# A change to a kernel

A Trainium2 kernel in raw Bass for eight cores. Each change is traced through the code before it is run; then its result is given, and at the end why.

## The inputs

From the reference program:

~~~python
kernel_name = 'mk_seq_preln_d1_jaxref_2048_480d27'
~~~

The reference program's inputs, by name, type and shape, before any split over the cores:

~~~text
L0_attn_u: float32 [1, 8192, 2048]
L0_attn_A_factors: float32 [8, 2, 2]
L0_attn_W_b_rank: float32 [2048, 64]
L0_attn_W_b_state: float32 [64, 256]
L0_attn_W_c_rank: float32 [256, 64]
L0_attn_W_c_model: float32 [64, 2048]
L0_attn_D_vec: float32 [2048]
L0_ffn_gate_w: int32 [8192, 2048]
L0_ffn_gate_scale: float32 [8192]
L0_ffn_up_w: int32 [8192, 2048]
L0_ffn_up_scale: float32 [8192]
L0_ffn_down_w: int32 [2048, 8192]
L0_ffn_down_scale: float32 [2048]
~~~

## The kernel

This version passes the check below. Parts that the changes do not touch are left out, as marked.

~~~python
import numpy as np
import concourse.bass as bass
import concourse.mybir as mybir
from concourse.bass_utils import run_bass_kernel_spmd
from contextlib import ExitStack
F32 = mybir.dt.float32
BF16 = mybir.dt.bfloat16
F16 = mybir.dt.float16
U8 = mybir.dt.uint8
AF = mybir.ActivationFunctionType
ALU = mybir.AluOpType
NCORE = 8
T = 1024
H = 512
KC = 16
D = 2048
NG = 4
NP = 8
UG = 3 * NP
NU = NG * UG
WB = NP * 128
NX = 8
NR = 3
NW = 3
EPS = 1e-5
def build_nc():
    nc = bass.Bass("TRN2", target_bir_lowering=False)
    u_in = nc.dram_tensor("u_in", [D, T], F32, kind="ExternalInput")
    w_d = nc.dram_tensor("w_d", [NU, 128, 4 * WB], U8, kind="ExternalInput")
    wbr_d = nc.dram_tensor("wbr_d", [128, KC * 64], F32, kind="ExternalInput")
    wcmt_d = nc.dram_tensor("wcmt_d", [128, KC * 64], F32, kind="ExternalInput")
    wbs_d = nc.dram_tensor("wbs_d", [64, 256], F32, kind="ExternalInput")
    wcr_d = nc.dram_tensor("wcr_d", [128, 128], F32, kind="ExternalInput")
    wcm_d = nc.dram_tensor("wcm_d", [64, D], F32, kind="ExternalInput")
    dv_d = nc.dram_tensor("dv_d", [128, KC], F32, kind="ExternalInput")
    dvr_d = nc.dram_tensor("dvr_d", [1, D], F32, kind="ExternalInput")
    af_d = nc.dram_tensor("af_d", [1, 32], F32, kind="ExternalInput")
    gsc_d = nc.dram_tensor("gsc_d", [128, 64], F32, kind="ExternalInput")
    usc_d = nc.dram_tensor("usc_d", [128, 64], F32, kind="ExternalInput")
    dsc_d = nc.dram_tensor("dsc_d", [128, KC], F32, kind="ExternalInput")
    out_d = nc.dram_tensor("out_d", [D, T], F32, kind="ExternalOutput")
    ctx = ExitStack()
    sb = lambda name, shape, dt: ctx.enter_context(nc.sbuf_tensor(name, shape, dt))
    sem = lambda name: ctx.enter_context(nc.semaphore(name))
    with nc.sbuf_tensor("xln", [128, KC * T], BF16) as xln:
# ... lines 46 to 48 left out
    sbe = lambda name, shape, dt: early.enter_context(nc.sbuf_tensor(name, shape, dt))
    with nc.sbuf_tensor("xu", [128, 3 * T], F16) as xu:
        pass
    xsq = sbe("xsq", [128, 4 * T], BF16)
    t3c = sbe("t3c", [128, D], BF16)
    rowa = sbe("rowa", [3, T], F32)
    rowc = sbe("rowc", [3, T], F32)
    cf = sbe("cf", [128, 2 * T], F16)
    early.close()
    xt = sb("xt", [128, 3 * NP * H], F16)
# ... lines 59 to 69 left out
    with nc.sbuf_tensor("x_sb", [128, KC * T], F32) as x_sb:
        pass
    hb = sb("hb", [128, 7 * NP * H], BF16)
    sg_sb = sb("sg_sb", [128, 4 * H], F32)
    early = ExitStack()
    with nc.sbuf_tensor("wt_sb", [128, 8 * 128], BF16) as wt_sb:
        pass
    q0_sb = sbe("q0_sb", [64, 256], F32)
    q1_sb = sbe("q1_sb", [64, 256], F32)
    q2_sb = sbe("q2_sb", [64, 256], F32)
    qt_sb = sbe("qt_sb", [128, 128], F32)
    wcr_sb = sbe("wcr_sb", [128, 128], F32)
    onesf = sbe("onesf", [128, 128], F32)
    ident = sbe("ident", [128, 128], F32)
    identb = sbe("identb", [128, 128], BF16)
    identh = sbe("identh", [128, 128], F16)
    wbr_f = sbe("wbr_f", [128, KC * 64], F32)
    wcm_f = sbe("wcm_f", [128, KC * 64], F32)
    wsum = sbe("wsum", [128, 64], F32)
    r2b = sbe("r2b", [128, T], BF16)
    early.close()
    ts0 = sb("ts0", [128, 4 * H], F32)
    ts1 = sb("ts1", [128, 4 * H], F32)
    ts_sb = (ts0, ts1)
# ... lines 94 to 102 left out
    dv_sb = sb("dv_sb", [128, KC], F32)
    dvq = sb("dvq", [128, KC], F32)
    dsum = sb("dsum", [128, 2], F32)
    ndm = sb("ndm", [128, 2], F32)
    st6 = sb("st6", [128, 8 * 6], F32)
    sm = sb("sm", [128, 12 * 8], F32)
    rcol = sb("rcol", [128, 2 * 8], BF16)
    t3x = sb("t3x", [128, T], BF16)
    t3w = sb("t3w", [65, D], BF16)
    zx = sb("zx", [65, T], BF16)
# ... lines 113 to 116 left out
    bank = [ctx.enter_context(nc.psum_tensor(f"bank{i}", [128, T], F32)) for i in range(4)]
    PA, PQ, PX, PS = bank
    Y = (PX, PS)
    PB = ((bank[0][:, 0:H], bank[0][:, H:T], bank[1][:, 0:H], bank[1][:, H:T]),
# ... lines 121 to 123 left out
    wbr_in = sem("wbr_in")
    wcm_in = sem("wcm_in")
    att_in = sem("att_in")
    t3w_in = sem("t3w_in")
    t3c_in = sem("t3c_in")
    scl_in = sem("scl_in")
    raw_in = [sem(f"raw_in{i}") for i in range(NR)]
    ident_set = sem("ident_set")
    idents_cp = sem("idents_cp")
    ones_set = sem("ones_set")
    zero_set = sem("zero_set")
    bfly = sem("bfly")
    wbr_sum = sem("wbr_sum")
    wbr_mm = sem("wbr_mm")
    wbr_cent = sem("wbr_cent")
    wcm_sum = sem("wcm_sum")
    wcm_mm = sem("wcm_mm")
    wcm_cent = sem("wcm_cent")
    wq1_done = sem("wq1_done")
    wdv_done = sem("wdv_done")
    wdv_sum = sem("wdv_sum")
    wdv_mm = sem("wdv_mm")
    wdv_cent = sem("wdv_cent")
    dvc_done = sem("dvc_done")
    dsum_done = sem("dsum_done")
    dsum_mm = sem("dsum_mm")
# ... lines 150 to 154 left out
    qt_mm = sem("qt_mm")
# ... lines 156 to 164 left out
    rowa_cp = sem("rowa_cp")
    rowc_cp = sem("rowc_cp")
    g_mm = sem("g_mm")
    g2_cp = [sem("g2_cp0"), sem("g2_cp1")]
    zx_cp = sem("zx_cp")
# ... lines 170 to 173 left out
    stat = sem("stat")
# ... lines 175 to 179 left out
    wt_done = sem("wt_done")
    r1_mm = sem("r1_mm")
    r1_cp = sem("r1_cp")
    r2_mm = sem("r2_mm")
    r2_cp = sem("r2_cp")
    sx_mm = sem("sx_mm")
    t3x_done = sem("t3x_done")
    cf_done = sem("cf_done")
    xr_done = sem("xr_done")
# ... lines 189 to 230 left out
    def xk(k, lo=0, hi=T):
        return x_sb[:, k * T + lo:k * T + hi]
    def tile8(a):
        return a.rearrange("p (t c) -> p t c", t=8)
    def sm8(i):
        return sm[:, i * 8:(i + 1) * 8]
    def res_chunk(n):
        gr, what, j = unit(n)
        ci = NP * gr + j - 1
        return ci if what == 0 and 0 <= ci < KC else None
    def xlnk(k, lo=0, hi=T):
        return xln[:, k * T + lo:k * T + hi]
    def xhk(k):
        return xh[:, k * T:(k + 1) * T]
    def half(hh):
        return hh * H, (hh + 1) * H
    def unit(n):
        gr, i = divmod(n + 2, UG)
        if i < 2 * NP:
            return gr, i % 2, i // 2
        return gr, 2, i - 2 * NP
    def c11_count(n):
        gr, what, j = unit(n)
        return 2 * NP * gr + (NP if what == 2 else 0) + j
    def pair_tiles(gr, j):
        return 2 * NP * gr + j, 2 * NP * gr + NP + j
    A11, A12, A22, S3, S1, S2, S4 = range(7)
    def wblk(n, b):
        return w_sb[(n + 2) % NW][:, b * WB:(b + 1) * WB]
    def wk(n, b, k):
        return w_sb[(n + 2) % NW][:, b * WB + k * 128:b * WB + (k + 1) * 128]
    B11, T3, B21, B22, T1, T2, T4 = range(7)
    def hk(b, j):
        return hb[:, (b * NP + j) * H:(b * NP + j + 1) * H]
    def xk16(b, k):
        if b < T1:
            o = ((b // 2) * NP + k) * T + (b % 2) * H
            return xh[:, o:o + H]
        o = ((b - T1) * NP + k) * H
        return xt[:, o:o + H]
    def xall(b):
        if b < T1:
            v = xh[:, (b // 2) * NP * T:(b // 2 + 1) * NP * T]
            v = v.rearrange("p (k s) -> p k s", s=T)
            return v[:, :, (b % 2) * H:(b % 2 + 1) * H]
        v = xt[:, (b - T1) * NP * H:(b - T1 + 1) * NP * H]
        return v.rearrange("p (k s) -> p k s", s=H)
    C11, U2, P1, U3 = range(4)
    def ts(n, i):
        return ts_sb[n % 2][:, i * H:(i + 1) * H]
    def sg(i):
        return sg_sb[:, i * H:(i + 1) * H]
    with nc.Block() as blk:
        @blk.sync
        def _(y):
            y.dma_start(wbr_f[:, :], wbr_d[:, :]).then_inc(wbr_in, 16)
            y.dma_start(wcm_f[:, :], wcmt_d[:, :]).then_inc(wcm_in, 16)
            per = KC // NX
            for q in range(NX):
                y.dma_start(x_v[:, per * q:per * (q + 1), :],
                            u_v[:, per * q:per * (q + 1), :]).then_inc(x_in[q], 16)
            for u in range(NR):
                y.dma_start(raw_sb[u][:, :], w_d[u, :, :]).then_inc(raw_in[u], 16)
            for c in range(KC):
                y.wait_ge(x_in[c * NX // KC], 16)
                y.dma_start(out_v[:, c, :], xk(c)).then_inc(x1_st, 16)
            y.dma_start(xs[:, :], u_v[:, 0, :]).then_inc(xs_in, 16)
            for u in range(NR, NU):
                if u < NR + 2:
                    y.wait_ge(conv0, 4 * (u - NR + 1))
                else:
                    y.wait_ge(conv, 2 * (u - NR - 1))
                y.dma_start(raw_sb[u % NR][:, :], w_d[u, :, :]).then_inc(raw_in[u % NR], 16)
                ci = res_chunk(u - 6)
                if ci is not None and ci > 0:
                    y.wait_ge(res_st, 16 * ci)
                    y.dma_start(xs[:, :], u_v[:, ci, :]).then_inc(xs_in, 16)
            y.wait_ge(out_st[1], 32 * 4 * (NG - 1))
            y.wait_ge(h_done, 4 * NP * NG)
            for i in range(2):
                y.dma_start(sg_sb[:, 2 * i * H:2 * (i + 1) * H],
                            out_v[:, (i + 1) * NP - 1, :]).then_inc(last_in[i], 16)
            n = NU - 3
            y.wait_ge(c22_done, n + 1)
            y.dma_start(out_v[:, KC - 1, H:T], sg(3)).then_inc(last_st, 16)
            y.wait_ge(c11_rd, c11_count(n))
            y.dma_start(out_v[:, NP - 1, 0:H], sg(0)).then_inc(last_st, 16)
            y.wait_ge(c21_done, n + 1)
            y.dma_start(out_v[:, KC - 1, 0:H], sg(2)).then_inc(last_st, 16)
            y.wait_ge(c12_done, n + 1)
            y.dma_start(out_v[:, NP - 1, H:T], sg(1)).then_inc(last_st, 16)
            y.wait_ge(last_st, 64)
        @blk.gpsimd
        def _(g):
            g.dma_start(t3w[0:64, :], wcm_d[:, :]).then_inc(t3w_in, 16)
            g.dma_start(t3w[64:65, :], dvr_d[:, :]).then_inc(t3w_in, 16)
            g.dma_start(gs_sb[:, :], gsc_d[:, :]).then_inc(scl_in, 16)
            g.dma_start(us_sb[:, :], usc_d[:, :]).then_inc(scl_in, 16)
            g.dma_start(ds_sb[:, :], dsc_d[:, :]).then_inc(scl_in, 16)
            g.wait_ge(ones_set, 1)
            g.affine_select(ident[:, :], onesf[:, :], pattern=[[1, 128]], base=0,
                            channel_multiplier=-1, compare_op=ALU.is_equal,
                            fill=0.0).then_inc(ident_set, 1)
            g.wait_ge(zero_set, 1)
            g.dma_start(t3c[64:65, :], dvr_d[:, :]).then_inc(t3c_in, 16)
            qs = (q0_sb, q1_sb)
            def butterfly(lvl):
                a, b = 1 << lvl, 128 >> lvl
                def v4(q):
                    return q[:, :].rearrange("p (a i b) -> p a i b", a=a, i=2, b=b)
                def fac(i):
                    col = lvl * 4 + 2 * i
                    f = af_sb[:, col:col + 2].unsqueeze(1).unsqueeze(3)
                    return f.to_broadcast([64, a, 2, b])
                src, dst, tmp = v4(qs[lvl % 2]), v4(qs[(lvl + 1) % 2]), v4(q2_sb)
                if lvl > 0:
                    g.wait_ge(bfly, 3 * lvl)
                g.tensor_mul(dst, src[:, :, 0:1, :].to_broadcast([64, a, 2, b]), fac(0)).then_inc(bfly, 1)
                g.tensor_mul(tmp, src[:, :, 1:2, :].to_broadcast([64, a, 2, b]), fac(1)).then_inc(bfly, 1)
                g.wait_ge(bfly, 3 * lvl + 2)
                g.tensor_add(dst, dst, tmp).then_inc(bfly, 1)
            g.wait_ge(af_in, 32)
            for lvl in range(8):
                butterfly(lvl)
            g.wait_ge(x1_st, 16 * KC)
            for n in range(NU - 3):
                gr, what, c = unit(n)
                ci = res_chunk(n)
                if ci is not None:
                    if c == 0:
                        for i in range(2):
                            g.wait_ge(out_st[i], 32 * 4 * gr)
                    g.wait_ge(res_done, 2 * (ci + 1))
                    g.dma_start(out_v[:, ci, :], xs[:, :], accum_op=ALU.add).then_inc(res_st, 16)
                if what == 2:
                    if c == 0:
                        g.wait_ge(res_st, 16 * min(KC, NP * (gr + 1) - 1))
                    if gr > 0:
                        g.wait_ge(out_st[c % 2], 32 * ((gr - 1) * 4 + c // 2 + 1))
                    g.wait_ge(c11_rd, c11_count(n))
                    g.wait_ge(ds_done, 3 * (gr * NP + c + 1))
                    g.dma_start(out_v[:, c, :], ts_sb[n % 2][:, 0:2 * H],
                                accum_op=ALU.add).then_inc(out_st[c % 2], 16)
                    g.dma_start(out_v[:, NP + c, :], ts_sb[n % 2][:, 2 * H:4 * H],
                                accum_op=ALU.add).then_inc(out_st[c % 2], 16)
            for i in range(2):
                g.wait_ge(out_st[i], 32 * (NG * NP // 2 - i))
        @blk.tensor
        def _(t):
            t.wait_ge(ones_set, 1)
            t.wait_ge(wbr_sum, 1)
            t.matmul(PS[:, 0:64], onesf[:, :], wsum[:, :], start=True, stop=True).then_inc(wbr_mm, 1)
            t.wait_ge(wcm_sum, 1)
            t.matmul(PS[:, H:H + 64], onesf[:, :], wsum[:, :],
                     start=True, stop=True).then_inc(wcm_mm, 1)
            t.wait_ge(dsum_done, 2)
            t.matmul(PS[:, 64:66], onesf[:, :], dsum[:, :], start=True, stop=True).then_inc(dsum_mm, 1)
            t.wait_ge(wdv_sum, 1)
            t.matmul(PS[:, H + 64:H + 128], onesf[:, :], wsum[:, :],
                     start=True, stop=True).then_inc(wdv_mm, 1)
            def t3c_tiles(half_of):
                t.wait_ge(idents_cp, 2)
                t.wait_ge(wq1_done, 1)
                t.wait_ge(ndm_done, 1)
                t.wait_ge(wdv_cent, 1)
                if half_of > 0:
                    t.wait_ge(t3c_cp, half_of)
                for i in range(8):
                    k = 8 * half_of + i
                    mm = t.matmul(PS[0:64, i * 128:(i + 1) * 128], wb[:, k * 128 + 64:(k + 1) * 128],
                                  identb[:, :], start=True, stop=True)
                mm.then_inc(t3c_mm, 1)
            def gram():
                t.wait_ge(t3c_cp, 2)
                for k in range(KC):
                    w = wb[:, k * 128 + 64:(k + 1) * 128]
                    mm = t.matmul(PS[0:64, 0:64], w, w, start=(k == 0), stop=(k == KC - 1))
                mm.then_inc(m_mm, 1)
            def state_t():
                t.wait_ge(ident_set, 1)
                t.wait_ge(bfly, 24)
                t.matmul(PS[:, H:H + 64], q0_sb[:, 0:128], ident[0:64, 0:64],
                         start=True, stop=True)
                t.matmul(PS[:, H + 64:H + 128], q0_sb[:, 128:256], ident[0:64, 0:64],
                         start=True, stop=True).then_inc(qt_mm, 1)
            def state_g():
                t.wait_ge(att_in, 32)
                t.wait_ge(qt_cp, 1)
                t.matmul(PS[0:64, H:H + 64], qt_sb[:, 0:64], wcr_sb[:, 0:64],
                         start=True, stop=False)
                t.matmul(PS[0:64, H:H + 64], qt_sb[:, 64:128], wcr_sb[:, 64:128],
                         start=False, stop=True).then_inc(gw_mm, 1)
            def pass_b(k):
                for hh in range(2):
                    lo, hi = half(hh)
                    mm = t.matmul(PQ[:, lo:hi], wb[:, k * 128:(k + 1) * 128], xlnk(k, lo, hi),
                                  start=(k == 0), stop=(k == KC - 1))
                mm.then_inc(b_mm, 1)
            for k in range(KC):
# ... lines 430 to 432 left out
                if k == 0:
                    t.wait_ge(wbr_cent, 1)
                    t.wait_ge(dvc_done, 4)
                for hh in range(2):
                    lo, hi = half(hh)
                    mm = t.matmul(PA[:, lo:hi], wa[:, k * 128:(k + 1) * 128], xlnk(k, lo, hi),
                                  start=st, stop=sp)
# ... lines 440 to 443 left out
                    mm = t.matmul(PX[0:3, lo:hi], wc[:, k * 4:k * 4 + 3], xsq[:, sq + lo:sq + hi],
                                  start=st, stop=sp)
                mm.then_inc(c_mm, 1)
                if k == 4:
                    t3c_tiles(0)
                if k == 6:
                    t3c_tiles(1)
                if k == 8:
                    gram()
                if k == 10:
                    state_t()
                if k == 12:
                    state_g()
                if k >= 6:
                    pass_b(k - 6)
            for k in range(KC - 6, KC):
                pass_b(k)
            t.wait_ge(gw_cp, 2)
            t.wait_ge(m_cp, 1)
            for hh in range(2):
                lo, hi = half(hh)
                t.wait_ge(p1s_cp[hh], 1)
                t.matmul(PS[:, lo:hi], g_sb[:, :], p1_sb[:, lo:hi],
                         start=True, stop=True).then_inc(g_mm, 1)
            for hh in range(2):
                lo, hi = half(hh)
                t.wait_ge(g2_cp[hh], 1)
                t.matmul(PQ[0:64, lo:hi], m_sb[:, :], g2_sb[0:64, lo:hi], start=False, stop=True,
                         skip_group_check=True).then_inc(mg_mm, 1)
            t.wait_ge(rowa_cp, 1)
            t.wait_ge(rowc_cp, 1)
            for i in range(8):
                t.matmul(PA[:, i * 6:i * 6 + 3], rowa[:, i * 128:(i + 1) * 128],
                         ident[0:3, 0:3], start=True, stop=True)
                mm = t.matmul(PA[:, i * 6 + 3:i * 6 + 6], rowc[:, i * 128:(i + 1) * 128],
                              ident[0:3, 0:3], start=True, stop=True)
            mm.then_inc(st_mm, 1)
            t.wait_ge(e_done, 2)
            for i in range(8):
# ... lines 483 to 485 left out
            def spread(ps, of, mm_sem):
                for i in range(8):
                    mm = t.matmul(ps[:, i * 128:(i + 1) * 128], of(i), identb[:, :],
                                  start=True, stop=True)
                    if i == 3:
                        mm.then_inc(mm_sem, 1)
                mm.then_inc(mm_sem, 1)
            t.wait_ge(rc_done, 1)
            spread(PQ, lambda i: rcol[:, i:i + 1].to_broadcast([128, 128]), r1_mm)
            t.wait_ge(rc_done, 2)
            spread(PX, lambda i: rcol[:, 8 + i:9 + i].to_broadcast([128, 128]), r2_mm)
            t.wait_ge(wt_done, 3)
            spread(PS, lambda i: wt_sb[:, i * 128:(i + 1) * 128], sx_mm)
            t.wait_ge(t3c_in, 16)
            def ymm(k):
                t.wait_ge(xu_done, k + 1)
                if k == 0:
                    t.wait_ge(t3x_done, 3)
                    t.wait_ge(r2_cp, 2)
                if k >= 2:
                    t.wait_ge(xln_done, k - 1)
                for hh in range(2):
                    lo, hi = half(hh)
                    t.matmul(Y[k % 2][:, lo:hi], t3c[0:97, k * 128:(k + 1) * 128], t3x[0:97, lo:hi],
                             start=True, stop=False)
                    mm = t.matmul(Y[k % 2][:, lo:hi], identh[:, :],
                                  xu[:, (k % 3) * T + lo:(k % 3) * T + hi], start=False, stop=True)
                mm.then_inc(y_mm, 1)
            def std(k, u):
                for i in range(4):
                    lo, hi = half(i % 2)
                    b = (A11, A12, S3, A22)[2 * (i // 2) + k // NP]
                    mm = t.matmul(PB[u][i], wk(u - 2, b, k % NP), xh[:, k * T + lo:k * T + hi],
                                  start=(k == 0), stop=(k == KC - 1))
                    if k == KC - 1:
                        mm.then_inc((std_gate, std_up)[u], 1)
                return mm
# ... lines 523 to 536 left out
            for n in range(NU - 2):
                gr, what, j = unit(n)
                BA, BB, BC, BD = PB[n % 2]
# ... lines 540 to 616 left out
                mm.then_inc(p3_mm, 1)
        @blk.scalar
        def _(s):
            s.dma_start(af_sb[:, :], af_d[0:1, :].to_broadcast([64, 32])).then_inc(af_in, 16)
            s.dma_start(q0_sb[:, :], wbs_d[:, :]).then_inc(af_in, 16)
            s.dma_start(wcr_sb[:, :], wcr_d[:, :]).then_inc(att_in, 16)
            s.dma_start(dv_sb[:, :], dv_d[:, :]).then_inc(att_in, 16)
            s.wait_ge(ones_set, 3)
            for k in range(KC):
                s.wait_ge(x_in[k * NX // KC], 16)
                if k >= 4:
                    s.wait_ge(c_mm, k - 3)
                s.activation(xsq[:, (k % 4) * T:(k % 4 + 1) * T], xk(k),
                             AF.Square).then_inc(x_sq, 1)
                if k in (6, 8):
                    i = (k - 6) // 2
                    s.wait_ge(t3c_mm, i + 1)
                    s.copy(t3c[0:64, i * T:(i + 1) * T], PS[0:64, :]).then_inc(t3c_cp, 1)
            def convert0(u, b):
                s.wait_ge(raw_in[u], 16)
                s.activation(wblk(u - 2, b), raw_sb[u][:, b * WB:(b + 1) * WB], AF.Identity,
                             bias=n128[:, :]).then_inc(conv0, 1)
            def rstd(i, var_sem):
                s.wait_ge(var_sem, 1)
                s.activation(sm8(8 + i), sm8(3 if i == 0 else 7), AF.Ln,
                             bias=eps_sb[:, :]).then_inc(ln_done, 1)
                s.wait_ge(ln_done, i + 1)
                s.activation(sm8(10 + i), sm8(8 + i), AF.Exp, scale=-0.5).then_inc(r_done, 1)
            s.wait_ge(a_mm, KC)
            s.copy(p1_sb[:, 0:H], PA[0:64, 0:H]).then_inc(p1s_cp[0], 1)
            s.wait_ge(p1s_cp[1], 1)
            s.copy(rowa[:, :], PA[64:67, :]).then_inc(rowa_cp, 1)
            s.wait_ge(g_mm, 1)
            s.copy(g2_sb[:, 0:H], PS[:, 0:H]).then_inc(g2_cp[0], 1)
            convert0(0, 0)
            rstd(0, var1)
# ... lines 653 to 661 left out
            s.wait_ge(sx_mm, 2)
            s.copy(t3x[64:128, :], PS[64:128, :]).then_inc(t3x_done, 1)
            convert0(0, 3)
            s.copy(zx[0:64, :], g2_sb[0:64, :]).then_inc(zx_cp, 1)
            s.activation(zx[64:65, :], rowa[0:1, :], AF.Identity, scale=-1.0).then_inc(zx_cp, 1)
            for k in range(KC):
                s.wait_ge(y_mm, k + 1)
                s.copy(xhk(k), Y[k % 2][:, :]).then_inc(xln_done, 1)
                if k % 4 == 3:
                    convert0(1, k // 4)
            s.wait_ge(scl_in, 48)
            s.wait_ge(x1_st, 16 * KC)
            def convert(n, b):
                if b == 0:
                    s.wait_ge(raw_in[(n + 2) % NR], 16 * ((n + 2) // NR + 1))
                    if n >= NW:
                        s.wait_ge(p3_mm, n - NW + 1)
                    elif n == 1:
                        s.wait_ge(std_gate, 4)
                    elif n == 2:
                        s.wait_ge(std_up, 4)
                s.activation(w_sb[(n + 2) % NW][:, b * WB:(b + 2) * WB],
                             raw_sb[(n + 2) % NR][:, b * WB:(b + 2) * WB], AF.Identity,
                             bias=n128[:, :]).then_inc(conv, 1)
# ... lines 686 to 694 left out
            for n in range(NU - 2):
                gr, what, j = unit(n)
                BA = PB[n % 2][0]
# ... lines 698 to 730 left out
        def _(v):
# ... lines 732 to 738 left out
            wbr_v = wbr_f[:, :].rearrange("p (k r) -> p k r", r=64)
            wcm_v = wcm_f[:, :].rearrange("p (k r) -> p k r", r=64)
            v.memset(wa_v[:, :, 64:128], 0.0)
            v.memset(t3c[64:128, :], 0.0)
            v.drain()
            v.memset(sel[0:64, 0:1], 2.0 / D)
            v.memset(sel[64:128, 1:2], 1.0 / D)
            v.memset(wa_v[:, :, 64:65], 1.0 / D)
            v.memset(wc_v[:, :, 0:1], 1.0 / D)
            v.memset(t3c[96:97, :], 1.0)
            v.drain().then_inc(zero_set, 1)
            v.wait_ge(zero_set, 1)
            v.memset(sm8(0), 0.0).then_inc(ones_set, 2)
            def stack_sum(src, sem_of):
                v.tensor_reduce(wsum[:, :], src[:, :].rearrange("p (k r) -> p r k", r=64),
                                axis=mybir.AxisListType.X, op=ALU.add).then_inc(sem_of, 1)
            def centre(dst, src, lo, sem_of):
                v.scalar_tensor_tensor(dst, PS[:, lo:lo + 64].unsqueeze(1).to_broadcast([128, KC, 64]),
                                       -1.0 / D, src, ALU.mult, ALU.add).then_inc(sem_of, 1)
            def cast(k):
                v.wait_ge(x_in[k * NX // KC], 16)
                v.tensor_copy(xlnk(k), xk(k)).then_inc(x_cast, 1)
            v.wait_ge(wbr_in, 16)
            stack_sum(wbr_f, wbr_sum)
            v.wait_ge(wbr_mm, 1)
            centre(wa_v[:, :, 0:64], wbr_v, 0, wbr_cent)
            v.wait_ge(wcm_in, 16)
            stack_sum(wcm_f, wcm_sum)
            v.wait_ge(att_in, 32)
            v.tensor_mul(dvq[:, :], dv_sb[:, :], dv_sb[:, :])
            v.tensor_scalar_mul(wa_v[:, :, 65:66], dv_sb[:, :].unsqueeze(2), 1.0 / D).then_inc(dvc_done, 1)
            v.drain()
            v.tensor_scalar_mul(wa_v[:, :, 66:67], dvq[:, :].unsqueeze(2), 1.0 / D).then_inc(dvc_done, 1)
            v.wait_ge(wcm_mm, 1)
            centre(wcm_v, wcm_v, H, wcm_cent)
            v.wait_ge(dvc_done, 2)
            for i in range(2):
                v.tensor_copy(wc_v[:, :, 1 + i:2 + i], wa_v[:, :, 65 + i:66 + i]).then_inc(dvc_done, 1)
                v.tensor_reduce(dsum[:, i:i + 1], wa_v[:, :, 65 + i], axis=mybir.AxisListType.X,
                                op=ALU.add).then_inc(dsum_done, 1)
            v.wait_ge(wcm_cent, 1)
            v.tensor_copy(wb_v[:, :, 64:128], wcm_v).then_inc(wq1_done, 1)
            v.wait_ge(ident_set, 1)
            v.tensor_copy(identb[:, :], ident[:, :]).then_inc(idents_cp, 1)
            v.tensor_copy(identh[:, :], ident[:, :]).then_inc(idents_cp, 1)
            cast(0)
            v.wait_ge(wq1_done, 1)
            v.tensor_mul(wcm_v, wcm_v,
                         dv_sb[:, :].unsqueeze(2).to_broadcast([128, KC, 64])).then_inc(wdv_done, 1)
            cast(1)
            v.wait_ge(wdv_done, 1)
            stack_sum(wcm_f, wdv_sum)
            cast(2)
            v.wait_ge(dsum_mm, 1)
            v.tensor_scalar_mul(ndm[:, :], PS[:, 64:66], -1.0).then_inc(ndm_done, 1)
            v.wait_ge(wdv_mm, 1)
            centre(wb_v[:, :, 0:64], wcm_v, H + 64, wdv_cent)
            for k in range(3, KC):
                cast(k)
                if k == 11:
                    v.wait_ge(m_mm, 1)
                    v.tensor_scalar_mul(m_sb[:, :], PS[0:64, 0:64], 0.5).then_inc(m_cp, 1)
                if k == 12:
                    v.wait_ge(qt_mm, 1)
                    v.tensor_copy(qt_sb[:, :], PS[:, H:H + 128]).then_inc(qt_cp, 1)
            v.memset(wt_sb[:, :], 0.0).then_inc(zero_set, 1)
            v.wait_ge(gw_mm, 1)
            for i in range(2):
                v.tensor_copy(g_sb[:, i * 64:(i + 1) * 64], PS[0:64, H:H + 64]).then_inc(gw_cp, 1)
            v.wait_ge(a_mm, KC)
            v.tensor_copy(p1_sb[:, H:T], PA[0:64, H:T]).then_inc(p1s_cp[1], 1)
            v.wait_ge(c_mm, KC)
            v.tensor_copy(rowc[:, :], PX[0:3, :]).then_inc(rowc_cp, 1)
            v.wait_ge(g_mm, 2)
            v.tensor_copy(g2_sb[:, H:T], PS[:, H:T]).then_inc(g2_cp[1], 1)
            for hh in range(2):
                lo, hi = half(hh)
                v.wait_ge(g2_cp[hh], 1)
                v.wait_ge(mg_mm, hh + 1)
                v.tensor_mul(e_sb[:, lo:hi], PQ[:, lo:hi], g2_sb[:, lo:hi]).then_inc(e_done, 1)
            m0, e1, e2, s0, f1, f2 = [tile8(st6[:, :])[:, :, i] for i in range(6)]
            tok = PA[:, H:H + 16].rearrange("p (t c) -> p t c", t=8)
            gyy, gxy = tok[:, :, 0], tok[:, :, 1]
            zm, v1, vv, r1, r2 = sm8(1), sm8(3), sm8(7), sm8(10), sm8(11)
            a0, a1, a2, a3 = sm8(0), sm8(4), sm8(5), sm8(6)
            mu, mr = sm8(2), sm8(6)
            def after(i):
                v.wait_ge(stat, i)
            v.wait_ge(st_mm, 1)
            v.tensor_copy(st6[:, :], PA[:, 0:48]).then_inc(stat, 1)
            after(1)
            v.tensor_mul(a0, m0, m0).then_inc(stat, 1)
            v.scalar_tensor_tensor(zm, m0, ndm[:, 0:1], e1, ALU.mult, ALU.add).then_inc(stat, 1)
            v.scalar_tensor_tensor(a2, m0, ndm[:, 1:2], e2, ALU.mult, ALU.add).then_inc(stat, 1)
# ... lines 833 to 874 left out
            def coef(k):
                v.tensor_scalar(cf[:, (k % 2) * T:(k % 2 + 1) * T], r1b[:, :], dv_sb[:, k:k + 1], 1.0,
                                ALU.mult, ALU.add).then_inc(cf_done, 1)
            def xuk(k):
                return xu[:, (k % 3) * T:(k % 3 + 1) * T]
            v.wait_ge(r_done, 2)
            v.tensor_copy(rcol[:, 8:16], r2).then_inc(rc_done, 1)
            wt_v = tile8(wt_sb[:, :])
            v.wait_ge(zero_set, 2)
            v.tensor_mul(wt_v[:, :, 0:64], r1.unsqueeze(2).to_broadcast([128, 8, 64]),
                         r2.unsqueeze(2).to_broadcast([128, 8, 64])).then_inc(wt_done, 1)
            v.scalar_tensor_tensor(wt_v[:, :, 64:65], mr.unsqueeze(2), -1.0, r2.unsqueeze(2),
                                   ALU.mult, ALU.mult).then_inc(wt_done, 1)
            v.scalar_tensor_tensor(wt_v[:, :, 96:97], mu.unsqueeze(2), -1.0, r2.unsqueeze(2),
                                   ALU.mult, ALU.mult).then_inc(wt_done, 1)
            coef(0)
            v.wait_ge(r2_mm, 2)
            v.tensor_copy(r2b[:, H:T], PX[:, H:T]).then_inc(r2_cp, 1)
            v.wait_ge(r2_cp, 2)
            v.tensor_mul(xuk(0), xlnk(0), r2b[:, :]).then_inc(xr_done, 1)
            for hh in range(2):
                lo, hi = half(hh)
                v.wait_ge(sx_mm, hh + 1)
                v.tensor_mul(t3x[0:64, lo:hi], PS[0:64, lo:hi],
                             g2_sb[0:64, lo:hi]).then_inc(t3x_done, 1)
            for k in range(1, KC + 1):
# ... lines 901 to 911 left out
            def x_sum(o, a, op, b):
                v.tensor_tensor(xall(o), xall(a), xall(b), op).then_inc(xt_done, 1)
            def w_s1(n):
                v.wait_ge(conv, 2 * (n + 1))
                v.tensor_add(wblk(n, S1), wblk(n, S3), wblk(n, A22)).then_inc(s_done, 1)
            def w_s3(n):
                v.tensor_sub(wblk(n, S3), wblk(n, A11), wblk(n, S3)).then_inc(s_done, 1)
            def w_s2(n):
                v.wait_ge(s_done, 4 * n + 1)
                v.tensor_sub(wblk(n, S2), wblk(n, S1), wblk(n, A11)).then_inc(s_done, 1)
            def w_s4(n):
                v.wait_ge(s_done, 4 * n + 3)
                v.tensor_sub(wblk(n, S4), wblk(n, A12), wblk(n, S2)).then_inc(s_done, 1)
            def h_tile(o, j, src, m, i):
                v.scalar_tensor_tensor(hk(o, j), src, us_sb[:, m:m + 1], sg(i),
                                       ALU.mult, ALU.mult).then_inc(h_done, 1)
            def h_sums(gr, j):
                n0 = NP * gr + j
                v.wait_ge(h_done, 4 * (n0 + 1))
                v.tensor_sub(hk(T1, j), hk(T3, j), hk(B11, j)).then_inc(t_done, 1)
                v.tensor_sub(hk(T3, j), hk(B22, j), hk(T3, j)).then_inc(t_done, 1)
                v.wait_ge(t_done, 4 * n0 + 1)
                v.tensor_sub(hk(T2, j), hk(B22, j), hk(T1, j)).then_inc(t_done, 1)
                v.wait_ge(t_done, 4 * n0 + 3)
                v.tensor_sub(hk(T4, j), hk(B21, j), hk(T2, j)).then_inc(t_done, 1)
# ... lines 937 to 955 left out
            def last_add(o, src, c, sem_of):
                v.scalar_tensor_tensor(sg(o), src, ds_sb[:, c:c + 1], sg(o),
                                       ALU.mult, ALU.add).then_inc(sem_of, 1)
            def last_unit(n):
                BA, BB, BC, BD = PB[n % 2]
# ... lines 961 to 981 left out
            for n in range(NU - 2):
                gr, what, j = unit(n)
                BA, BB, BC, BD = PB[n % 2]
# ... lines 985 to 1054 left out
_NC_CACHE = None
def kernel(L0_attn_u, L0_attn_A_factors, L0_attn_W_b_rank, L0_attn_W_b_state,
# ... lines 1057 to 1065 left out
    def lobyte(a):
        return np.ascontiguousarray(
            a.view(np.uint8).reshape(a.shape + (4,))[..., 0])
    def blocks(a, rows, rows2, lo, mid, hi):
        def blk(r, lo, hi):
            return a[r * 128:(r + 1) * 128, lo:hi].reshape(128, NP, 128).transpose(2, 1, 0)
        four = [blk(rows, lo, mid), blk(rows, mid, hi), blk(rows2, mid, hi), blk(rows2, lo, mid)]
        return np.stack(four, axis=1).reshape(128, 4 * WB)
# ... lines 1074 to 1100 left out
    if _NC_CACHE is None:
        _NC_CACHE = build_nc()
# ... lines 1103 to 1119 left out
~~~

## The check

Each version is built for the chip and then run in the instruction-level simulator with its race detector on. The run must end, and the outputs must be finite and agree with the reference within bounds. A version can fail by a data race, a semaphore race, a deadlock, NaN or inf, wrong values, a read of memory that it has not written, or a refusal by the build. The simulator fills memory that was never written with NaN and refuses most reads of bytes that still belong to an earlier tile. The race detector takes semaphore waits and drains, with what follows from them, as order. Queue order serves between TensorE's matmuls and transposes, except in the row-tile case below; on another engine it does not order a compute instruction's write after an earlier compute instruction's read, whatever the distance. It also counts as data races, when nothing orders them, two engines on one PSUM bank and 32-partition quadrant, reads included; two matmuls from different row tiles of one tiling mode into one bank and quadrant; and two Pool instructions in which different Q7 cores both read or both write the same 16 partitions, the cores being counted from each operand's start partition. A wait on an engine's compute instruction covers its earlier compute instructions. Most reads of SBUF or PSUM bytes last written under another tensor's name are refused, padding included.

## Change 1, to the kernel above

~~~diff
--- before.py
+++ after.py
@@ -23,6 +23,7 @@
 NR = 3
 NW = 3
 EPS = 1e-5
+LAG = 7
 def build_nc():
     nc = bass.Bass("TRN2", target_bir_lowering=False)
     u_in = nc.dram_tensor("u_in", [D, T], F32, kind="ExternalInput")
@@ -51,8 +52,7 @@
         pass
     xsq = sbe("xsq", [128, 4 * T], BF16)
     t3c = sbe("t3c", [128, D], BF16)
-    rowa = sbe("rowa", [3, T], F32)
-    rowc = sbe("rowc", [3, T], F32)
+    rows = sbe("rows", [35, T], F32)
     cf = sbe("cf", [128, 2 * T], F16)
     early.close()
     xt = sb("xt", [128, 3 * NP * H], F16)
@@ -72,7 +72,7 @@
     hb = sb("hb", [128, 7 * NP * H], BF16)
     sg_sb = sb("sg_sb", [128, 4 * H], F32)
     early = ExitStack()
-    with nc.sbuf_tensor("wt_sb", [128, 8 * 128], BF16) as wt_sb:
+    with nc.sbuf_tensor("wt_sb", [128, 8 * 64], BF16) as wt_sb:
         pass
     q0_sb = sbe("q0_sb", [64, 256], F32)
     q1_sb = sbe("q1_sb", [64, 256], F32)
@@ -104,9 +104,9 @@
     dvq = sb("dvq", [128, KC], F32)
     dsum = sb("dsum", [128, 2], F32)
     ndm = sb("ndm", [128, 2], F32)
-    st6 = sb("st6", [128, 8 * 6], F32)
+    st6 = sb("st6", [128, 8 * 35], F32)
     sm = sb("sm", [128, 12 * 8], F32)
-    rcol = sb("rcol", [128, 2 * 8], BF16)
+    rcol = sb("rcol", [128, 3 * 8], BF16)
     t3x = sb("t3x", [128, T], BF16)
     t3w = sb("t3w", [65, D], BF16)
     zx = sb("zx", [65, T], BF16)
@@ -124,6 +124,7 @@
     wbr_in = sem("wbr_in")
     wcm_in = sem("wcm_in")
     att_in = sem("att_in")
+    dv_in = sem("dv_in")
     t3w_in = sem("t3w_in")
     t3c_in = sem("t3c_in")
     scl_in = sem("scl_in")
@@ -132,6 +133,7 @@
     idents_cp = sem("idents_cp")
     ones_set = sem("ones_set")
     zero_set = sem("zero_set")
+    wt_zero = sem("wt_zero")
     bfly = sem("bfly")
     wbr_sum = sem("wbr_sum")
     wbr_mm = sem("wbr_mm")
@@ -182,6 +184,7 @@
     r1_cp = sem("r1_cp")
     r2_mm = sem("r2_mm")
     r2_cp = sem("r2_cp")
+    sa_mm = sem("sa_mm")
     sx_mm = sem("sx_mm")
     t3x_done = sem("t3x_done")
     cf_done = sem("cf_done")
@@ -284,11 +287,12 @@
         @blk.sync
         def _(y):
             y.dma_start(wbr_f[:, :], wbr_d[:, :]).then_inc(wbr_in, 16)
-            y.dma_start(wcm_f[:, :], wcmt_d[:, :]).then_inc(wcm_in, 16)
             per = KC // NX
             for q in range(NX):
                 y.dma_start(x_v[:, per * q:per * (q + 1), :],
                             u_v[:, per * q:per * (q + 1), :]).then_inc(x_in[q], 16)
+                if q == 0:
+                    y.dma_start(wcm_f[:, :], wcmt_d[:, :]).then_inc(wcm_in, 16)
             for u in range(NR):
                 y.dma_start(raw_sb[u][:, :], w_d[u, :, :]).then_inc(raw_in[u], 16)
             for c in range(KC):
@@ -322,16 +326,18 @@
             y.wait_ge(last_st, 64)
         @blk.gpsimd
         def _(g):
-            g.dma_start(t3w[0:64, :], wcm_d[:, :]).then_inc(t3w_in, 16)
-            g.dma_start(t3w[64:65, :], dvr_d[:, :]).then_inc(t3w_in, 16)
+            g.memset(t3c[64:128, :], 0.0).then_inc(zero_set, 1)
+            g.wait_ge(zero_set, 1)
+            g.memset(t3c[96:97, :], 1.0).then_inc(zero_set, 1)
+            g.memset(rows[:, :], 0.0).then_inc(zero_set, 1)
             g.dma_start(gs_sb[:, :], gsc_d[:, :]).then_inc(scl_in, 16)
             g.dma_start(us_sb[:, :], usc_d[:, :]).then_inc(scl_in, 16)
             g.dma_start(ds_sb[:, :], dsc_d[:, :]).then_inc(scl_in, 16)
             g.wait_ge(ones_set, 1)
+            g.wait_ge(zero_set, 3)
             g.affine_select(ident[:, :], onesf[:, :], pattern=[[1, 128]], base=0,
                             channel_multiplier=-1, compare_op=ALU.is_equal,
                             fill=0.0).then_inc(ident_set, 1)
-            g.wait_ge(zero_set, 1)
             g.dma_start(t3c[64:65, :], dvr_d[:, :]).then_inc(t3c_in, 16)
             qs = (q0_sb, q1_sb)
             def butterfly(lvl):
@@ -352,6 +358,10 @@
             g.wait_ge(af_in, 32)
             for lvl in range(8):
                 butterfly(lvl)
+            g.dma_start(t3w[0:64, :], wcm_d[:, :]).then_inc(t3w_in, 16)
+            g.dma_start(t3w[64:65, :], dvr_d[:, :]).then_inc(t3w_in, 16)
+            g.wait_ge(qt_mm, 1)
+            g.memset(wt_sb[:, :], 0.0).then_inc(wt_zero, 1)
             g.wait_ge(x1_st, 16 * KC)
             for n in range(NU - 3):
                 gr, what, c = unit(n)
@@ -380,14 +390,17 @@
             t.wait_ge(ones_set, 1)
             t.wait_ge(wbr_sum, 1)
             t.matmul(PS[:, 0:64], onesf[:, :], wsum[:, :], start=True, stop=True).then_inc(wbr_mm, 1)
-            t.wait_ge(wcm_sum, 1)
-            t.matmul(PS[:, H:H + 64], onesf[:, :], wsum[:, :],
-                     start=True, stop=True).then_inc(wcm_mm, 1)
-            t.wait_ge(dsum_done, 2)
-            t.matmul(PS[:, 64:66], onesf[:, :], dsum[:, :], start=True, stop=True).then_inc(dsum_mm, 1)
-            t.wait_ge(wdv_sum, 1)
-            t.matmul(PS[:, H + 64:H + 128], onesf[:, :], wsum[:, :],
-                     start=True, stop=True).then_inc(wdv_mm, 1)
+            def wcm_mean():
+                t.wait_ge(wcm_sum, 1)
+                t.matmul(PS[:, H:H + 64], onesf[:, :], wsum[:, :],
+                         start=True, stop=True).then_inc(wcm_mm, 1)
+            def wdv_mean():
+                t.wait_ge(dsum_done, 2)
+                t.matmul(PS[:, 64:66], onesf[:, :], dsum[:, :],
+                         start=True, stop=True).then_inc(dsum_mm, 1)
+                t.wait_ge(wdv_sum, 1)
+                t.matmul(PS[:, H + 64:H + 128], onesf[:, :], wsum[:, :],
+                         start=True, stop=True).then_inc(wdv_mm, 1)
             def t3c_tiles(half_of):
                 t.wait_ge(idents_cp, 2)
                 t.wait_ge(wq1_done, 1)
@@ -414,7 +427,7 @@
                 t.matmul(PS[:, H + 64:H + 128], q0_sb[:, 128:256], ident[0:64, 0:64],
                          start=True, stop=True).then_inc(qt_mm, 1)
             def state_g():
-                t.wait_ge(att_in, 32)
+                t.wait_ge(att_in, 16)
                 t.wait_ge(qt_cp, 1)
                 t.matmul(PS[0:64, H:H + 64], qt_sb[:, 0:64], wcr_sb[:, 0:64],
                          start=True, stop=False)
@@ -433,6 +446,8 @@
                 if k == 0:
                     t.wait_ge(wbr_cent, 1)
                     t.wait_ge(dvc_done, 4)
+                if k == LAG:
+                    t.wait_ge(wdv_cent, 1)
                 for hh in range(2):
                     lo, hi = half(hh)
                     mm = t.matmul(PA[:, lo:hi], wa[:, k * 128:(k + 1) * 128], xlnk(k, lo, hi),
@@ -444,19 +459,23 @@
                     mm = t.matmul(PX[0:3, lo:hi], wc[:, k * 4:k * 4 + 3], xsq[:, sq + lo:sq + hi],
                                   start=st, stop=sp)
                 mm.then_inc(c_mm, 1)
-                if k == 4:
+                if k == 1:
+                    wcm_mean()
+                if k == 5:
+                    wdv_mean()
+                if k == 7:
                     t3c_tiles(0)
-                if k == 6:
+                if k == 9:
                     t3c_tiles(1)
-                if k == 8:
+                if k == 11:
                     gram()
-                if k == 10:
+                if k == 12:
                     state_t()
-                if k == 12:
+                if k == 14:
                     state_g()
-                if k >= 6:
-                    pass_b(k - 6)
-            for k in range(KC - 6, KC):
+                if k >= LAG:
+                    pass_b(k - LAG)
+            for k in range(KC - LAG, KC - 5):
                 pass_b(k)
             t.wait_ge(gw_cp, 2)
             t.wait_ge(m_cp, 1)
@@ -465,6 +484,8 @@
                 t.wait_ge(p1s_cp[hh], 1)
                 t.matmul(PS[:, lo:hi], g_sb[:, :], p1_sb[:, lo:hi],
                          start=True, stop=True).then_inc(g_mm, 1)
+            for k in range(KC - 5, KC):
+                pass_b(k)
             for hh in range(2):
                 lo, hi = half(hh)
                 t.wait_ge(g2_cp[hh], 1)
@@ -473,10 +494,8 @@
             t.wait_ge(rowa_cp, 1)
             t.wait_ge(rowc_cp, 1)
             for i in range(8):
-                t.matmul(PA[:, i * 6:i * 6 + 3], rowa[:, i * 128:(i + 1) * 128],
-                         ident[0:3, 0:3], start=True, stop=True)
-                mm = t.matmul(PA[:, i * 6 + 3:i * 6 + 6], rowc[:, i * 128:(i + 1) * 128],
-                              ident[0:3, 0:3], start=True, stop=True)
+                mm = t.matmul(PA[:, i * 35:(i + 1) * 35], rows[:, i * 128:(i + 1) * 128],
+                              ident[0:35, 0:35], start=True, stop=True)
             mm.then_inc(st_mm, 1)
             t.wait_ge(e_done, 2)
             for i in range(8):
@@ -494,8 +513,10 @@
             spread(PQ, lambda i: rcol[:, i:i + 1].to_broadcast([128, 128]), r1_mm)
             t.wait_ge(rc_done, 2)
             spread(PX, lambda i: rcol[:, 8 + i:9 + i].to_broadcast([128, 128]), r2_mm)
+            t.wait_ge(wt_done, 1)
+            spread(PS[0:64, :], lambda i: rcol[:, 16 + i:17 + i].to_broadcast([128, 64]), sa_mm)
             t.wait_ge(wt_done, 3)
-            spread(PS, lambda i: wt_sb[:, i * 128:(i + 1) * 128], sx_mm)
+            spread(PS[64:128, :], lambda i: wt_sb[:, i * 64:(i + 1) * 64], sx_mm)
             t.wait_ge(t3c_in, 16)
             def ymm(k):
                 t.wait_ge(xu_done, k + 1)
@@ -617,10 +638,10 @@
                 mm.then_inc(p3_mm, 1)
         @blk.scalar
         def _(s):
+            s.dma_start(dv_sb[:, :], dv_d[:, :]).then_inc(dv_in, 16)
             s.dma_start(af_sb[:, :], af_d[0:1, :].to_broadcast([64, 32])).then_inc(af_in, 16)
             s.dma_start(q0_sb[:, :], wbs_d[:, :]).then_inc(af_in, 16)
             s.dma_start(wcr_sb[:, :], wcr_d[:, :]).then_inc(att_in, 16)
-            s.dma_start(dv_sb[:, :], dv_d[:, :]).then_inc(att_in, 16)
             s.wait_ge(ones_set, 3)
             for k in range(KC):
                 s.wait_ge(x_in[k * NX // KC], 16)
@@ -628,8 +649,8 @@
                     s.wait_ge(c_mm, k - 3)
                 s.activation(xsq[:, (k % 4) * T:(k % 4 + 1) * T], xk(k),
                              AF.Square).then_inc(x_sq, 1)
-                if k in (6, 8):
-                    i = (k - 6) // 2
+                if k in (9, 11):
+                    i = (k - 9) // 2
                     s.wait_ge(t3c_mm, i + 1)
                     s.copy(t3c[0:64, i * T:(i + 1) * T], PS[0:64, :]).then_inc(t3c_cp, 1)
             def convert0(u, b):
@@ -645,7 +666,7 @@
             s.wait_ge(a_mm, KC)
             s.copy(p1_sb[:, 0:H], PA[0:64, 0:H]).then_inc(p1s_cp[0], 1)
             s.wait_ge(p1s_cp[1], 1)
-            s.copy(rowa[:, :], PA[64:67, :]).then_inc(rowa_cp, 1)
+            s.copy(rows[0:3, :], PA[64:67, :]).then_inc(rowa_cp, 1)
             s.wait_ge(g_mm, 1)
             s.copy(g2_sb[:, 0:H], PS[:, 0:H]).then_inc(g2_cp[0], 1)
             convert0(0, 0)
@@ -663,7 +684,7 @@
             s.copy(t3x[64:128, :], PS[64:128, :]).then_inc(t3x_done, 1)
             convert0(0, 3)
             s.copy(zx[0:64, :], g2_sb[0:64, :]).then_inc(zx_cp, 1)
-            s.activation(zx[64:65, :], rowa[0:1, :], AF.Identity, scale=-1.0).then_inc(zx_cp, 1)
+            s.activation(zx[64:65, :], rows[0:1, :], AF.Identity, scale=-1.0).then_inc(zx_cp, 1)
             for k in range(KC):
                 s.wait_ge(y_mm, k + 1)
                 s.copy(xhk(k), Y[k % 2][:, :]).then_inc(xln_done, 1)
@@ -739,16 +760,12 @@
             wbr_v = wbr_f[:, :].rearrange("p (k r) -> p k r", r=64)
             wcm_v = wcm_f[:, :].rearrange("p (k r) -> p k r", r=64)
             v.memset(wa_v[:, :, 64:128], 0.0)
-            v.memset(t3c[64:128, :], 0.0)
             v.drain()
             v.memset(sel[0:64, 0:1], 2.0 / D)
             v.memset(sel[64:128, 1:2], 1.0 / D)
             v.memset(wa_v[:, :, 64:65], 1.0 / D)
             v.memset(wc_v[:, :, 0:1], 1.0 / D)
-            v.memset(t3c[96:97, :], 1.0)
-            v.drain().then_inc(zero_set, 1)
-            v.wait_ge(zero_set, 1)
-            v.memset(sm8(0), 0.0).then_inc(ones_set, 2)
+            v.drain().then_inc(ones_set, 2)
             def stack_sum(src, sem_of):
                 v.tensor_reduce(wsum[:, :], src[:, :].rearrange("p (k r) -> p r k", r=64),
                                 axis=mybir.AxisListType.X, op=ALU.add).then_inc(sem_of, 1)
@@ -758,57 +775,59 @@
             def cast(k):
                 v.wait_ge(x_in[k * NX // KC], 16)
                 v.tensor_copy(xlnk(k), xk(k)).then_inc(x_cast, 1)
-            v.wait_ge(wbr_in, 16)
-            stack_sum(wbr_f, wbr_sum)
-            v.wait_ge(wbr_mm, 1)
-            centre(wa_v[:, :, 0:64], wbr_v, 0, wbr_cent)
-            v.wait_ge(wcm_in, 16)
-            stack_sum(wcm_f, wcm_sum)
-            v.wait_ge(att_in, 32)
+            v.wait_ge(dv_in, 16)
             v.tensor_mul(dvq[:, :], dv_sb[:, :], dv_sb[:, :])
             v.tensor_scalar_mul(wa_v[:, :, 65:66], dv_sb[:, :].unsqueeze(2), 1.0 / D).then_inc(dvc_done, 1)
             v.drain()
             v.tensor_scalar_mul(wa_v[:, :, 66:67], dvq[:, :].unsqueeze(2), 1.0 / D).then_inc(dvc_done, 1)
-            v.wait_ge(wcm_mm, 1)
-            centre(wcm_v, wcm_v, H, wcm_cent)
+            v.wait_ge(wbr_in, 16)
+            stack_sum(wbr_f, wbr_sum)
             v.wait_ge(dvc_done, 2)
             for i in range(2):
                 v.tensor_copy(wc_v[:, :, 1 + i:2 + i], wa_v[:, :, 65 + i:66 + i]).then_inc(dvc_done, 1)
                 v.tensor_reduce(dsum[:, i:i + 1], wa_v[:, :, 65 + i], axis=mybir.AxisListType.X,
                                 op=ALU.add).then_inc(dsum_done, 1)
-            v.wait_ge(wcm_cent, 1)
-            v.tensor_copy(wb_v[:, :, 64:128], wcm_v).then_inc(wq1_done, 1)
+            v.wait_ge(wbr_mm, 1)
+            centre(wa_v[:, :, 0:64], wbr_v, 0, wbr_cent)
             v.wait_ge(ident_set, 1)
             v.tensor_copy(identb[:, :], ident[:, :]).then_inc(idents_cp, 1)
             v.tensor_copy(identh[:, :], ident[:, :]).then_inc(idents_cp, 1)
             cast(0)
+            cast(1)
+            v.wait_ge(wcm_in, 16)
+            stack_sum(wcm_f, wcm_sum)
+            cast(2)
+            v.wait_ge(wcm_mm, 1)
+            centre(wcm_v, wcm_v, H, wcm_cent)
+            cast(3)
+            v.wait_ge(wcm_cent, 1)
+            v.tensor_copy(wb_v[:, :, 64:128], wcm_v).then_inc(wq1_done, 1)
             v.wait_ge(wq1_done, 1)
             v.tensor_mul(wcm_v, wcm_v,
                          dv_sb[:, :].unsqueeze(2).to_broadcast([128, KC, 64])).then_inc(wdv_done, 1)
-            cast(1)
+            cast(4)
             v.wait_ge(wdv_done, 1)
             stack_sum(wcm_f, wdv_sum)
-            cast(2)
+            cast(5)
             v.wait_ge(dsum_mm, 1)
             v.tensor_scalar_mul(ndm[:, :], PS[:, 64:66], -1.0).then_inc(ndm_done, 1)
             v.wait_ge(wdv_mm, 1)
             centre(wb_v[:, :, 0:64], wcm_v, H + 64, wdv_cent)
-            for k in range(3, KC):
+            for k in range(6, KC):
                 cast(k)
-                if k == 11:
+                if k == 13:
                     v.wait_ge(m_mm, 1)
                     v.tensor_scalar_mul(m_sb[:, :], PS[0:64, 0:64], 0.5).then_inc(m_cp, 1)
-                if k == 12:
+                if k == 14:
                     v.wait_ge(qt_mm, 1)
                     v.tensor_copy(qt_sb[:, :], PS[:, H:H + 128]).then_inc(qt_cp, 1)
-            v.memset(wt_sb[:, :], 0.0).then_inc(zero_set, 1)
             v.wait_ge(gw_mm, 1)
             for i in range(2):
                 v.tensor_copy(g_sb[:, i * 64:(i + 1) * 64], PS[0:64, H:H + 64]).then_inc(gw_cp, 1)
             v.wait_ge(a_mm, KC)
             v.tensor_copy(p1_sb[:, H:T], PA[0:64, H:T]).then_inc(p1s_cp[1], 1)
             v.wait_ge(c_mm, KC)
-            v.tensor_copy(rowc[:, :], PX[0:3, :]).then_inc(rowc_cp, 1)
+            v.tensor_copy(rows[32:35, :], PX[0:3, :]).then_inc(rowc_cp, 1)
             v.wait_ge(g_mm, 2)
             v.tensor_copy(g2_sb[:, H:T], PS[:, H:T]).then_inc(g2_cp[1], 1)
             for hh in range(2):
@@ -816,7 +835,7 @@
                 v.wait_ge(g2_cp[hh], 1)
                 v.wait_ge(mg_mm, hh + 1)
                 v.tensor_mul(e_sb[:, lo:hi], PQ[:, lo:hi], g2_sb[:, lo:hi]).then_inc(e_done, 1)
-            m0, e1, e2, s0, f1, f2 = [tile8(st6[:, :])[:, :, i] for i in range(6)]
+            m0, e1, e2, s0, f1, f2 = [tile8(st6[:, :])[:, :, i] for i in (0, 1, 2, 32, 33, 34)]
             tok = PA[:, H:H + 16].rearrange("p (t c) -> p t c", t=8)
             gyy, gxy = tok[:, :, 0], tok[:, :, 1]
             zm, v1, vv, r1, r2 = sm8(1), sm8(3), sm8(7), sm8(10), sm8(11)
@@ -825,7 +844,7 @@
             def after(i):
                 v.wait_ge(stat, i)
             v.wait_ge(st_mm, 1)
-            v.tensor_copy(st6[:, :], PA[:, 0:48]).then_inc(stat, 1)
+            v.tensor_copy(st6[:, :], PA[:, 0:280]).then_inc(stat, 1)
             after(1)
             v.tensor_mul(a0, m0, m0).then_inc(stat, 1)
             v.scalar_tensor_tensor(zm, m0, ndm[:, 0:1], e1, ALU.mult, ALU.add).then_inc(stat, 1)
@@ -877,24 +896,23 @@
                                 ALU.mult, ALU.add).then_inc(cf_done, 1)
             def xuk(k):
                 return xu[:, (k % 3) * T:(k % 3 + 1) * T]
+            coef(0)
             v.wait_ge(r_done, 2)
             v.tensor_copy(rcol[:, 8:16], r2).then_inc(rc_done, 1)
+            v.tensor_mul(rcol[:, 16:24], r1, r2).then_inc(wt_done, 1)
             wt_v = tile8(wt_sb[:, :])
-            v.wait_ge(zero_set, 2)
-            v.tensor_mul(wt_v[:, :, 0:64], r1.unsqueeze(2).to_broadcast([128, 8, 64]),
-                         r2.unsqueeze(2).to_broadcast([128, 8, 64])).then_inc(wt_done, 1)
-            v.scalar_tensor_tensor(wt_v[:, :, 64:65], mr.unsqueeze(2), -1.0, r2.unsqueeze(2),
+            v.wait_ge(wt_zero, 1)
+            v.scalar_tensor_tensor(wt_v[:, :, 0:1], mr.unsqueeze(2), -1.0, r2.unsqueeze(2),
                                    ALU.mult, ALU.mult).then_inc(wt_done, 1)
-            v.scalar_tensor_tensor(wt_v[:, :, 96:97], mu.unsqueeze(2), -1.0, r2.unsqueeze(2),
+            v.scalar_tensor_tensor(wt_v[:, :, 32:33], mu.unsqueeze(2), -1.0, r2.unsqueeze(2),
                                    ALU.mult, ALU.mult).then_inc(wt_done, 1)
-            coef(0)
             v.wait_ge(r2_mm, 2)
             v.tensor_copy(r2b[:, H:T], PX[:, H:T]).then_inc(r2_cp, 1)
             v.wait_ge(r2_cp, 2)
             v.tensor_mul(xuk(0), xlnk(0), r2b[:, :]).then_inc(xr_done, 1)
             for hh in range(2):
                 lo, hi = half(hh)
-                v.wait_ge(sx_mm, hh + 1)
+                v.wait_ge(sa_mm, hh + 1)
                 v.tensor_mul(t3x[0:64, lo:hi], PS[0:64, lo:hi],
                              g2_sb[0:64, lo:hi]).then_inc(t3x_done, 1)
             for k in range(1, KC + 1):
~~~

### Trace

1. The hunks, in order.
- `LAG = 7` is new.
- `rows` [35,T] replaces `rowa` and `rowc`, so `cf` moves 4096 bytes down.
- `wt_sb` is halved to 8*64 columns; `st6` grows to 8*35 columns; `rcol` grows to 24 columns.
- Semaphores `dv_in`, `wt_zero` and `sa_mm` are new.
- Sync: the `wcm_f` load goes behind the first x load.
- Pool: takes over the `t3c` memsets, clears `rows`, sends `t3w` later, clears `wt_sb` after `qt_mm`.
- PE: means move to k=1 and k=5; t3c tiles, gram and state steps are later; pass_b has lag 7 and its last five follow the g matmuls; one 35-row transpose; the PS spread is split in two.
- ACT: `dv_sb` loads first under `dv_in`; t3c copies at k=9 and 11; `rows` replaces `rowa`.
- DVE: the `zero_set` drain now increments `ones_set`; preparation is reordered; `coef(0)` is earlier; t3x waits on `sa_mm`.

2. Space in the first early region. `xsq` is 8192 bytes, `t3c` 4096, `rows` 4096, `cf` 4096, which makes 20480 below `xt`'s 24576. `rows` lies at 12288, where `rowa` was. `cf` lies at 16384, still inside the last 8192-byte third of `xt`, as before. An `xt` write of that third covers `cf` in either place, so the ordering relation stays the same.

3. `wt_sb` is 1024 bytes and shares its start with `q0_sb`, also 1024. Its clearing is `g.wait_ge(qt_mm, 1)` then `g.memset(wt_sb[:, :], 0.0)`. `qt_mm` is on the last matmul that reads `q0_sb`, behind `bfly` 24. The memset writes all 128 partitions under the new name, and DVE waits `wt_zero` before its two columns. No byte is read under the old name.

4. Pool cores. `memset(t3c[64:128])` counts core 0 from partition 64, so partition 96 belongs to core 2 there and to core 0 in `memset(t3c[96:97])`. Can the two writes race? `g.wait_ge(zero_set, 1)` stands between them. The `rows` memset touches partitions 0 to 34 only, away from both. `affine_select` starts at 0 and would give partitions 64 to 127 to cores 4 to 7, but `g.wait_ge(zero_set, 3)` precedes it. All three increments are needed for 3, and only one has been issued at the wait for 1. The DMA into `t3c[64:65]` is also behind that wait, and PE reads `t3c` after `t3c_in`.

5. `rows` against its other writers. DVE waits `ident_set`, which follows `zero_set` 3, so `rows[32:35]` comes after the clear. ACT's `rows[0:3]` comes after `p1s_cp[1]` from DVE, later than the same wait. Start partition 32 is a quadrant start. Rows 3 to 31 stay zero, so the transpose sees no NaN.

6. The transpose: `rows[:, i*128:...]` is K=35, M=128; `ident[0:35, 0:35]` gives 35 columns; eight make 280 fp32, inside the 512 of PA's first bank. Column 32 is row 32, which matches `(0, 1, 2, 32, 33, 34)`. `tile8` gives c=35. PA's earlier readers end before `rowa_cp` and `p1s_cp[1]`, both waited. The `tok` columns remain in the other bank.

7. `ones_set`: `v.drain().then_inc(ones_set, 2)` finishes the memsets first. The removed memset of `sm8(0)` had no printed reader; `a0` is written by `tensor_mul(a0, m0, m0)` first. The increment to 1 is in omitted lines (`ones_set` 3 stays reachable if it is unchanged).

8. DVE preparation. `dvq` to its use has a drain; `wa` columns 65 and 66 to `wc` have `dvc_done` 2. `dsum_done` now precedes the wbr `centre`, which reads PS[:,0:64]. Does the matmul into PS[:,64:66], in the same bank, collide with that read? PE waits `wbr_cent` at k=0, long before `wdv_mean` at k=5. `wsum` is rewritten only after `wbr_mm`, then after `wcm_mm`. The in-place `centre(wcm_v, wcm_v)` follows the sum's read through `wcm_sum` to `wcm_mm`. The in-place multiply follows `wq1_done`.

9. Deadlock by hand. PE k=1 needs cast 1, then `wcm_mean`; DVE has cast 0 and 1 before that sum and waits `wcm_mm` after cast 2. PE k=5 needs cast 5, which precedes DVE's wait on `dsum_mm`; `wdv_sum` precedes it too. PE k=6 needs cast 6, behind `wdv_cent`, which needs only `wdv_mm`. PE k=7 finds `wdv_cent` and `ndm_done` reachable. ACT at k=9 has issued its Square (`c_mm` 6) before waiting for `t3c_mm` 1 from PE k=7. PE's second tiles at k=9 need `t3c_cp` 1 from there. ACT k=11 needs `c_mm` 8 and `t3c_mm` 2; gram at k=11 needs `t3c_cp` 2. DVE waits `m_mm` after cast 13 and `qt_mm` after cast 14; PE's `state_t` at k=12 needs neither. `state_g` at k=14 needs cast 14 and `qt_cp`, both available. No cycle.

10. PS banks on that path. Gram writes the first bank after ACT's copies; `state_t` writes the second. DVE reads the first at k=13 and the second at k=14. `state_g` writes the second after `qt_cp`, and the g matmuls follow `m_cp` and `gw_cp` 2.

11. pass_b: in the loop 0 to 8, then 9 and 10, then 11 to 15 after the g matmuls; sixteen in all. They write PQ while ACT and DVE read PS. The mg matmuls add into PQ after the last. `wb` is ready through the wait at `k == LAG`.

12. `att_in` falls to 16 with `wcr_sb` alone, and `state_g` asks 16. `dv_sb` is read after `dv_in`. `t3w` is a separate tensor whose consumers are omitted; its two increments are still issued without depending on those consumers.

13. The split spread. `PS[0:64, :]` takes a stationary of 64 broadcast columns, and the output is `rcol` per token. `PS[64:128, :]` starts at partition 64, matching a column tile; `wt_v` columns 0 and 32 land on partitions 64 and 96, opposite `dvr` and the ones row. While DVE reads partitions 0 to 63, PE may write partitions 64 to 127 of the same bank. The Trainium skill's PSUM page says accesses in different quadrants of one bank run clean, and that a first matmul clears only the quadrants written. ACT waits `sx_mm` 2. `ymm` reuses PS after `t3x_done` 3.

14. `wt_done`: the `rcol` product increments first and PE asks 1, then 3. All three are DVE instructions in queue order. `r1` and `r2` are covered by `r_done` 2.

15. `coef(0)` moves ahead of `v.wait_ge(r_done, 2)` and reads all of `r1b`. Was that wait what ordered the `r1b` writes? `r1_cp` exists, but both the copies and any DVE wait on it lie in omitted lines 653–661 and 833–874. The parallel code waits `r2_cp` 2 before using `r2b`. Nothing printed shows a fault here, though it is not shown closed either. `cf`'s first slot has no earlier printed reader.

16. No printed line fails. The riskiest new access is the early `coef(0)` read of `r1b`, which rests on an omitted wait. If that wait is absent the result is a data race. Among fully printed places the riskiest is the shared-bank spread, closed by `PS[64:128, :]` lying in other quadrants. A pass is expected.

Verdict before the run: it passes the check (chance of passing: 72 in 100).

### Result

The version passed the check.

## Why change 1 passed

A near version failed with a data race:

~~~text
RaceCondition: Single-core race (core 0)
WRITE(wt_sb) without proper synchronization with prior op WRITE(raw0) that updates raw_in0 to 16, but this WRITE only waited on raw_in0 >= 0. The prior op is SDMA packets on HWDGE queue of SP (qSPDynamicHW) engines 0,1,2,3,4,5,6,7,8,9,10,11,12,13,14,15 (#10 on engine 0).
Prior Instruction I-56 :  SP DMACopy out=[dt.uint8@raw0_set:[[4096, 128], [1, 4096]]] in=[dt.uint8@w_d_set:[[4096, 128], [1, 4096]]] queue=qSPDynamicHW mode=Copy oob_is_err=True cce_op=AluOpType.bypass single_packet=False ant_dge_precooked=True  update:S[raw_in0]+=16
[cut]
~~~

From that version to this one:

~~~diff
--- before.py
+++ after.py
@@ -73,4 +73,6 @@
     sg_sb = sb("sg_sb", [128, 4 * H], F32)
     early = ExitStack()
+    with nc.sbuf_tensor("wt_sb", [128, 8 * 64], BF16) as wt_sb:
+        pass
     q0_sb = sbe("q0_sb", [64, 256], F32)
     q1_sb = sbe("q1_sb", [64, 256], F32)
@@ -86,5 +88,4 @@
     wsum = sbe("wsum", [128, 64], F32)
     r2b = sbe("r2b", [128, T], BF16)
-    wt_sb = sbe("wt_sb", [128, 8 * 64], BF16)
     early.close()
     ts0 = sb("ts0", [128, 4 * H], F32)
@@ -360,4 +361,5 @@
             g.dma_start(t3w[0:64, :], wcm_d[:, :]).then_inc(t3w_in, 16)
             g.dma_start(t3w[64:65, :], dvr_d[:, :]).then_inc(t3w_in, 16)
+            g.wait_ge(qt_mm, 1)
             g.memset(wt_sb[:, :], 0.0).then_inc(wt_zero, 1)
             g.wait_ge(x1_st, 16 * KC)
~~~

The easiest place to break was the clear of `wt_sb`, which moves from DVE to Pool and lies on reused bytes. In this version `wt_sb` is declared just before `q0_sb` and freed at once, so its 1024 bytes are those of `q0_sb`. The last butterfly level leaves its result in `q0_sb`, and PE's `state_t` reads it. `g.wait_ge(qt_mm, 1)` holds the memset until those matmuls end. Before the change DVE's own `v.wait_ge(qt_mm, 1)` came ahead of its memset.

The near version put `wt_sb` last, after `r2b`. The printed tensors from `q0_sb` to `r2b` add to 16128 bytes, so `wt_sb` ended at 17152, 768 past the 16384 that `ts0` and `ts1` cover. The message says what is there: `raw0`, filled by an SP DMA that updates `raw_in0`, against a WRITE(wt_sb), likely Pool's memset, that waited on `raw_in0 >= 0`. Moving `wt_sb` to the start keeps it off `raw0`; the added wait orders it against `q0_sb`. The near version does not show what happens without the wait in the new place: not run.

The deciding rule, from the message: a write to bytes another engine's DMA fills must be ordered against that DMA through a semaphore. This version adds no such wait; it keeps `wt_sb` off those bytes instead.

On a chip. No chip run of this version is shown, and a pass in the simulator leaves that open.

The trace in hindsight. The forecast was right. Step 3 covered the place that the near version got wrong: `wt_sb` shares its start with `q0_sb`, which keeps it off `raw0`, and `g.wait_ge(qt_mm, 1)` orders the clear there. It did not add up the 16128 bytes that make the start the safe place, and step 16 named other accesses as riskiest. Step 7 rested on left-out lines for the first `ones_set` increment, step 9 for the waits on casts, step 12 for the consumers of `t3w`, and step 15 for the ordering of `r1b` before `coef(0)`. The result settles step 15's doubt for the checker: no race is reported there.

To carry over. When a scratch tensor is laid over reused bytes and its clear moves to another engine, add up where it ends, list each tensor sharing those bytes, and find that engine's wait for every earlier reader or writer.
